# Moving four of the 26 embedding tables from the one-hot matmul path to indirect-DMA gathers with Vector-engine sums, and shortening the index split on GpSimd

A Trainium2 kernel in raw Bass, reviewed for correctness before it was run.

## The reference

~~~python
import numpy as np
import jax
import jax.numpy as jnp
def _softmax(x, axis=-1):
    return jax.nn.softmax(x, axis=axis)
def _gelu(x):
    return jax.nn.gelu(x, approximate=True)
def _silu(x):
    return jax.nn.silu(x)
def _sigmoid(x):
    return jax.nn.sigmoid(x)
def _layernorm(x, axis=-1, eps=1e-05):
    m = jnp.mean(x, axis=axis, keepdims=True)
    v = jnp.var(x, axis=axis, keepdims=True)
    return (x - m) / jnp.sqrt(v + eps)
def _scatter_add(tgt, idx, src, axis=0):
    return tgt.at[idx].add(src)
def _segment_sum(src, seg, n):
    return jax.ops.segment_sum(src, seg, n)
kernel_name = 'mk_rec_standalone_d1_rec_r8_f362c4'
def setup_inputs(seed: int=0):
    np.random.seed(seed)
    _w = jnp.asarray
    def _rec_inputs():
        import jax
        import jax.numpy as jnp
        _rk = jax.random.key(seed)
        r_dense_features = -0.000520686 + 1.00062 * jax.random.normal(jax.random.fold_in(_rk, 1), (512, 512), jnp.float32)
        r_sparse_features = jax.random.randint(jax.random.fold_in(_rk, 2), (26, 512, 50), 0, 12500, jnp.int32)
        return (r_dense_features, r_sparse_features)
    r_dense_features, r_sparse_features = _rec_inputs()
    def _L0_rec_setup():
        import jax, jax.numpy as jnp
        import numpy as np
        NUM_TABLES = 26
        NUM_EMB = 12500
        EMB_DIM = 64
        DENSE_DIM = 512
        BATCH = 512
        BAG = 50
        HIDDEN_OUT = 512
        def _mlp(x, w1, b1, w2, b2):
            h = jax.nn.relu(x @ w1.T + b1)
            return jax.nn.relu(h @ w2.T + b2)
        key = jax.random.key(seed)
        ks = jax.random.split(key, 12)
        dense_features = jax.random.normal(ks[0], (BATCH, DENSE_DIM), dtype=jnp.float32)
        sparse_features = jax.random.randint(ks[1], (NUM_TABLES, BATCH, BAG), 0, NUM_EMB, dtype=jnp.int64)
        emb_tables = jax.random.normal(ks[2], (NUM_TABLES, NUM_EMB, EMB_DIM), dtype=jnp.float32) * 0.01
        d_w1 = jax.random.normal(ks[3], (DENSE_DIM, DENSE_DIM), dtype=jnp.float32) * (1.0 / np.sqrt(DENSE_DIM))
        d_b1 = jnp.zeros((DENSE_DIM,), dtype=jnp.float32)
        d_w2 = jax.random.normal(ks[4], (EMB_DIM, DENSE_DIM), dtype=jnp.float32) * (1.0 / np.sqrt(DENSE_DIM))
        d_b2 = jnp.zeros((EMB_DIM,), dtype=jnp.float32)
        feat_dim = EMB_DIM * NUM_TABLES + EMB_DIM
        o_w1 = jax.random.normal(ks[5], (HIDDEN_OUT, feat_dim), dtype=jnp.float32) * (1.0 / np.sqrt(feat_dim))
        o_b1 = jnp.zeros((HIDDEN_OUT,), dtype=jnp.float32)
        o_w2 = jax.random.normal(ks[6], (1, HIDDEN_OUT), dtype=jnp.float32) * (1.0 / np.sqrt(HIDDEN_OUT))
        o_b2 = jnp.zeros((1,), dtype=jnp.float32)
        return dict(dense_features=dense_features, sparse_features=sparse_features, emb_tables=emb_tables, d_w1=d_w1, d_b1=d_b1, d_w2=d_w2, d_b2=d_b2, o_w1=o_w1, o_b1=o_b1, o_w2=o_w2, o_b2=o_b2)
    _L0_rec_all = _L0_rec_setup()
    _L0_rec_in = {k: v for k, v in _L0_rec_all.items() if k in ('emb_tables', 'd_w1', 'd_b1', 'd_w2', 'd_b2', 'o_w1', 'o_b1', 'o_w2', 'o_b2')}
    del _L0_rec_all
    return {'r_dense_features': r_dense_features, 'r_sparse_features': r_sparse_features, 'L0_rec_emb_tables': _L0_rec_in['emb_tables'], 'L0_rec_d_w1': _L0_rec_in['d_w1'], 'L0_rec_d_b1': _L0_rec_in['d_b1'], 'L0_rec_d_w2': _L0_rec_in['d_w2'], 'L0_rec_d_b2': _L0_rec_in['d_b2'], 'L0_rec_o_w1': _L0_rec_in['o_w1'], 'L0_rec_o_b1': _L0_rec_in['o_b1'], 'L0_rec_o_w2': _L0_rec_in['o_w2'], 'L0_rec_o_b2': _L0_rec_in['o_b2']}
def reference(r_dense_features, r_sparse_features, L0_rec_emb_tables, L0_rec_d_w1, L0_rec_d_b1, L0_rec_d_w2, L0_rec_d_b2, L0_rec_o_w1, L0_rec_o_b1, L0_rec_o_w2, L0_rec_o_b2):
    import jax
    import jax.numpy as jnp
    def _L0_rec_ref(dense_features, sparse_features, emb_tables, d_w1, d_b1, d_w2, d_b2, o_w1, o_b1, o_w2, o_b2):
        import jax, jax.numpy as jnp
        import numpy as np
        NUM_TABLES = 26
        NUM_EMB = 12500
        EMB_DIM = 64
        DENSE_DIM = 512
        BATCH = 512
        BAG = 50
        HIDDEN_OUT = 512
        def _mlp(x, w1, b1, w2, b2):
            h = jax.nn.relu(x @ w1.T + b1)
            return jax.nn.relu(h @ w2.T + b2)
        dense_x = _mlp(dense_features, d_w1, d_b1, d_w2, d_b2)
        pooled = jax.vmap(lambda tbl, idx: jnp.take(tbl, idx, axis=0).sum(axis=1))(emb_tables, sparse_features)
        B = dense_features.shape[0]
        emb_x = jnp.transpose(pooled, (1, 0, 2)).reshape(B, -1)
        features = jnp.concatenate([dense_x, emb_x], axis=1)
        logits = _mlp(features, o_w1, o_b1, o_w2, o_b2)
        return logits
    y = _L0_rec_ref(r_dense_features, r_sparse_features, L0_rec_emb_tables, L0_rec_d_w1, L0_rec_d_b1, L0_rec_d_w2, L0_rec_d_b2, L0_rec_o_w1, L0_rec_o_b1, L0_rec_o_w2, L0_rec_o_b2)
    return y
_drawn_inputs = setup_inputs
def setup_inputs(seed=0):
    import zlib
    import numpy as np
    out = dict(_drawn_inputs(seed))
    spreads = {'L0_rec_d_b1': (0.0, 0.1), 'L0_rec_d_b2': (0.0, 0.1), 'L0_rec_o_b1': (0.0, 0.1)}
    factors = {}
    for name, (base, spread) in spreads.items():
        noise = np.random.default_rng([zlib.crc32(name.encode()), seed]).standard_normal(out[name].shape)
        drawn = base * np.exp(spread * noise) if base else spread * noise
        out[name] = jnp.asarray(drawn.astype(out[name].dtype))
    for name, factor in factors.items():
        out[name] = (out[name] * factor).astype(out[name].dtype)
    return out
~~~

## The kernel before

This version passed the check below.

~~~python
from contextlib import ExitStack
import concourse.bass as bass
from concourse import mybir
def embedding_bag_mlp_program(nc, dense_T, bag_index, tables, d_w1T, d_b1, d_w2T, d_b2,
                              o_w1T, o_b1, o_w2T, o_b2, logits):
    fp32, bf16 = mybir.dt.float32, mybir.dt.bfloat16
    ALU = mybir.AluOpType
    ACT = mybir.ActivationFunctionType
    AX = mybir.AxisListType
    P = 128
    T, V, E = tables.shape
    DD, B = dense_T.shape
    HID = o_w1T.shape[1]
    BAG = 50
    ROWS = -(-V // P)
    LAST = V - (P - 1) * ROWS
    HALF = P // 2
    SLOT = P
    NSLOT = B // SLOT
    PAIRS = SLOT // 2
    GROUP = 512 // ROWS
    CHUNK = 2 * GROUP
    GROUPS = [(q, min(GROUP, PAIRS - q)) for q in range(0, PAIRS, GROUP)]
    CHUNKS = [(q, min(CHUNK, PAIRS - q)) for q in range(0, PAIRS, CHUNK)]
    NC, NG = len(CHUNKS), len(GROUPS)
    AHEAD = 2
    PIECES = 7
    PW = ROWS // PIECES * E
    PIECE_AT = {(1, 1): 0, (1, 4): 1, (2, 0): 2, (2, 3): 3, (2, 5): 4, (3, 1): 5, (3, 4): 6}
    MAGIC = 1.5 * 2.0 ** 23
    KD, KH, KF = DD // P, HID // P, T * E // P
    assert ROWS % PIECES == 0 and T % 2 == 0 and NSLOT % 2 == 0 and NSLOT * NC % 2 == 0
    assert NSLOT * NG % 2 == 0 and BAG <= HALF
    ctx = ExitStack()
    with ctx:
        def sb(name, shape, dt):
            return ctx.enter_context(nc.sbuf_tensor(name, shape, dt))
        def pb(name, shape, dt=fp32):
            return ctx.enter_context(nc.psum_tensor(name, shape, dt))
        def sem(name):
            return ctx.enter_context(nc.semaphore(name))
        tab = [sb(f"table{i}", [P, ROWS * E], fp32) for i in range(2)]
        res = [sb(f"residual{i}", [P, ROWS * E], fp32) for i in range(2)]
        counts = [sb(f"counts{i}", [P, SLOT * ROWS], bf16) for i in range(2)]
        oh_hi = [sb(f"onehot_hi{i}", [P, CHUNK, P], bf16) for i in range(2)]
        oh_lo = [sb(f"onehot_lo{i}", [P, CHUNK, ROWS], bf16) for i in range(2)]
        pooled = sb("pooled", [P, NSLOT * T * E], fp32)
        idx = [sb(f"bag_index{i}", [P, B // 2], fp32) for i in range(2)]
        hi2 = [sb(f"hi_twice{i}", [P, B // 2, 2], bf16) for i in range(2)]
        lo2 = [sb(f"lo_twice{i}", [P, B // 2, 2], bf16) for i in range(2)]
        quot, hi_f = (sb(n, [P, B // 2], fp32) for n in ("quotient", "hi_float"))
        inv_rows = sb("inverse_rows", [P, 1], fp32)
        ramp = sb("ramp", [P, P], bf16)
        ident = sb("ident", [P, P], fp32)
        part_sum = [sb(f"part_sum{i}", [P, E], fp32) for i in range(2)]
        dense_x = sb("dense_x", [E, B], fp32)
        b_d1 = sb("bias_d1", [P, KH], fp32)
        b_d2 = sb("bias_d2", [E, 1], fp32)
        b_o1 = sb("bias_o1", [P, KH], fp32)
        b_o2 = sb("bias_o2", [1, 1], fp32)
        w_o2 = sb("weight_o2", [P, KH], fp32)
        out_row = hi_f[0:1, :], quot[0:1, :]
        parts = [x[:, :].bitcast(bf16) for x in tab]
        parts_h = [x.rearrange("p (w h) -> p w h", h=2) for x in parts]
        res_h = [x[:, :].bitcast(bf16).rearrange("p (w h) -> p w h", h=2) for x in res]
        pooled_s = pooled[:, :].rearrange("p (s f) -> p s f", s=NSLOT)
        xT = res[1][:, 0:KD * B].rearrange("p (k n) -> p k n", k=KD)
        w_d1 = res[1][:, KD * B:KD * (B + HID)].rearrange("p (k n) -> p k n", k=KD)
        w_d2 = res[1][:, KD * (B + HID):KD * (B + HID) + KH * E].rearrange("p (k n) -> p k n", k=KH)
        h_d = pooled[:, 0:KH * B].rearrange("p (k n) -> p k n", k=KH)
        KW = (ROWS * E) // HID
        w_a = tab[0][:, 0:KW * HID].rearrange("p (k n) -> p k n", k=KW)
        w_b = res[0][:, 0:(KF - KW) * HID].rearrange("p (k n) -> p k n", k=KF - KW)
        w_dense = res[0][0:E, (KF - KW) * HID:(KF - KW + 1) * HID]
        h_o = res[1][:, 0:KH * B].rearrange("p (k n) -> p k n", k=KH)
        KC = (KF + 1) // 2
        feat = [counts[k // KC][:, :].bitcast(fp32)[:, (k % KC) * B:(k % KC + 1) * B] for k in range(KF)]
        w_feat = [w_a[:, k, :] if k < KW else w_b[:, k - KW, :] for k in range(KF)]
        ps_cnt = [pb(f"ps_counts{i}", [P, 2, 512]) for i in range(2)]
        ps_acc = [pb(f"ps_pooled{i}", [P, 512]) for i in range(2)]
        ps_mlp = [pb(f"ps_mlp{i}", [P, 512]) for i in range(2)]
        constants = sem("constants")
        tails_zero = sem("tails_zero")
        table_loaded = [sem(f"table_loaded{i}") for i in range(2)]
        index_loaded = [sem(f"index_loaded{i}") for i in range(2)]
        index_split = sem("index_split")
        onehot_ready = sem("onehot_ready")
        group_ready = sem("group_ready")
        counts_ready = sem("counts_ready")
        residual_ready = sem("residual_ready")
        parts_ready = sem("parts_ready")
        slot_done = sem("slot_done")
        reduced = sem("reduced")
        acc_free = sem("acc_free")
        dense_loaded = sem("dense_loaded")
        weights_loaded = sem("weights_loaded")
        mlp_ready = sem("mlp_ready")
        mlp_used = sem("mlp_used")
        feat_ready = sem("feat_ready")
        feat_used = [sem(f"feat_used{i}") for i in range(2)]
        out_stored = sem("out_stored")
        GT, CT = NSLOT * NG, NSLOT * NC
        LOADS = 3 * 16
        LOOPS = T // 2 - 1
        def groups_before(s, c):
            return s * NG + min(2 * c, NG)
        block = ctx.enter_context(nc.Block())
        @block.sync
        def _(sp):
            def load_table(t, i):
                for p0, p1 in ((0, 112), (112, P - 1)):
                    sp.dma_start(tab[i][p0:p1, :],
                                 tables[t, p0 * ROWS:p1 * ROWS, :].rearrange("(p r) e -> p (r e)", r=ROWS)
                                 ).then_inc(table_loaded[i], 16)
                sp.dma_start(tab[i][P - 1:P, 0:LAST * E],
                             tables[t, (P - 1) * ROWS:V, :].rearrange("(p r) e -> p (r e)", p=1)
                             ).then_inc(table_loaded[i], 16)
            sp.wait_ge(tails_zero, 2)
            load_table(0, 0)
            with nc.allow_non_contiguous_dma(reason="bias columns, once"):
                for dst, src in ((xT, dense_T.rearrange("(k p) n -> p k n", p=P)),
                                 (w_d1, d_w1T.rearrange("(k p) n -> p k n", p=P)),
                                 (w_d2, d_w2T.rearrange("(k p) n -> p k n", p=P)),
                                 (b_d1[:, :], d_b1.rearrange("(k p) -> p k", p=P)),
                                 (b_d2[:, :], d_b2.rearrange("(p n) -> p n", n=1)),
                                 (b_o1[:, :], o_b1.rearrange("(k p) -> p k", p=P)),
                                 (b_o2[:, :], o_b2.rearrange("(p n) -> p n", n=1)),
                                 (w_o2[:, :], o_w2T.rearrange("(k p) n -> p (k n)", p=P))):
                    sp.dma_start(dst, src).then_inc(dense_loaded, 16)
            load_table(1, 1)
            with sp.Fori(0, LOOPS) as u:
                sp.wait_ge(slot_done, u * (2 * NSLOT) + NSLOT)
                load_table(u * 2 + 2, 0)
                sp.wait_ge(slot_done, u * (2 * NSLOT) + 2 * NSLOT)
                load_table(u * 2 + 3, 1)
            sp.wait_ge(slot_done, (T - 1) * NSLOT)
            for dst, src in ((w_a, o_w1T[E:E + KW * P, :].rearrange("(k p) n -> p k n", p=P)),
                             (w_b, o_w1T[E + KW * P:, :].rearrange("(k p) n -> p k n", p=P)),
                             (w_dense, o_w1T[0:E, :])):
                sp.dma_start(dst, src).then_inc(weights_loaded, 16)
            sp.wait_ge(mlp_used, 2 * KH + 3)
            for h in range(2):
                sp.dma_start(logits[h * (B // 2):(h + 1) * (B // 2), :].rearrange("b n -> n b"), out_row[h]
                             ).then_inc(out_stored, 16)
            sp.wait_ge(out_stored, 32)
        @block.gpsimd
        def _(pool):
            nc.gpsimd.iota(ramp[:, :], pattern=[[1, P]], base=0, channel_multiplier=0,
                           allow_small_or_imprecise_dtypes=True).then_inc(constants, 1)
            nc.gpsimd.memset(ident[:, :], 0.0).then_inc(constants, 1)
            pool.wait_ge(constants, 2)
            nc.gpsimd.affine_select(out=ident[:, :], in_=ident[:, :], compare_op=ALU.not_equal, fill=1.0,
                                    base=0, pattern=[[-1, P]], channel_multiplier=1).then_inc(constants, 1)
            nc.gpsimd.memset(inv_rows[:, :], 1.0 / ROWS)
            pool.drain()
            def load_index(t, i):
                pool.dma_start(idx[i][:, :], bag_index[t, :, :]).then_inc(index_loaded[i], 16)
            def split_index(t, i, turn, load):
                two = [P, B // 2, 2]
                pool.wait_ge(index_loaded[i], turn * 16 + 16)
                nc.gpsimd.tensor_tensor(quot[:, :], idx[i][:, :], inv_rows[:, :].broadcast_to([P, B // 2]), ALU.mult)
                pool.drain()
                nc.gpsimd.tensor_scalar(hi_f[:, :], quot[:, :], -(ROWS - 1) / (2.0 * ROWS), None, ALU.add)
                pool.drain()
                nc.gpsimd.tensor_scalar(quot[:, :], hi_f[:, :], MAGIC, None, ALU.add)
                pool.drain()
                nc.gpsimd.tensor_scalar(hi_f[:, :], quot[:, :], -MAGIC, None, ALU.add)
                pool.drain()
                nc.gpsimd.tensor_scalar(quot[:, :], hi_f[:, :], -float(ROWS), None, ALU.mult)
                pool.drain()
                if not (isinstance(t, int) and t < 2):
                    pool.wait_ge(onehot_ready, t * CT - CT)
                nc.gpsimd.tensor_tensor(lo2[i][:, :, :], idx[i][:, :].unsqueeze(2).broadcast_to(two),
                                        quot[:, :].unsqueeze(2).broadcast_to(two), ALU.add
                                        ).then_inc(index_split, 1)
                nc.gpsimd.tensor_copy(hi2[i][:, :, :], hi_f[:, :].unsqueeze(2).broadcast_to(two)
                                      ).then_inc(index_split, 1)
                pool.drain()
                if load:
                    load_index(t + 2, i)
            load_index(0, 0)
            load_index(1, 1)
            split_index(0, 0, 0, True)
            split_index(1, 1, 0, True)
            with pool.Fori(1, LOOPS) as u:
                split_index(u * 2, 0, u, True)
                split_index(u * 2 + 1, 1, u, True)
            split_index(T - 2, 0, LOOPS, False)
            split_index(T - 1, 1, LOOPS, False)
        @block.vector
        def _(dve):
            def onehots(t, i, n):
                k, c = divmod(n, NC)
                q0, m = CHUNKS[c]
                if n == 0:
                    dve.wait_ge(index_split, t * 2 + 2)
                if n >= 2 or not isinstance(t, int) or t >= 1:
                    dve.wait_ge(group_ready, t * GT + groups_before(*divmod(n - 1, NC)))
                col = k * PAIRS + q0
                for dst, src, w in ((oh_hi[n % 2], hi2[i], P), (oh_lo[n % 2], lo2[i], ROWS)):
                    shape = [P, m, w // 2, 2]
                    last = nc.vector.tensor_tensor(
                        dst[:, 0:m, :].rearrange("p m (w two) -> p m w two", two=2),
                        src[:, col:col + m, :].unsqueeze(2).broadcast_to(shape),
                        ramp[:, 0:w].rearrange("p (w two) -> p w two", two=2).unsqueeze(1).broadcast_to(shape),
                        ALU.is_equal)
                last.then_inc(onehot_ready, 1)
            def residual(t, i, x, turn):
                if x == 0:
                    dve.wait_ge(table_loaded[i], turn * LOADS + LOADS)
                w = slice(x * PW, (x + 1) * PW)
                nc.vector.tensor_tensor(res[i][:, w], tab[i][:, w], parts_h[i][:, w, 1], ALU.subtract
                                        ).then_inc(residual_ready, 1)
            def last_part(t, i, x):
                w = slice(x * PW, (x + 1) * PW)
                dve.wait_ge(residual_ready, t * PIECES + x + 1)
                nc.vector.tensor_tensor(parts_h[i][:, w, 0], res[i][:, w], res_h[i][:, w, 1], ALU.subtract
                                        ).then_inc(parts_ready, 1)
            def pool_slot(t, k):
                s = t * NSLOT + k
                acc = ps_acc[k % 2]
                dve.wait_ge(slot_done, s + 1)
                nc.vector.tensor_reduce(part_sum[k % 2][:, :], acc[:, 0:2 * E].rearrange("p (e h) -> p e h", h=2),
                                        AX.X, ALU.add).then_inc(reduced, 1)
                dve.wait_ge(reduced, s + 1)
                nc.vector.tensor_tensor(pooled_s[:, k, bass.ds(t * E, E)], part_sum[k % 2][:, :], acc[:, 2 * E:3 * E],
                                        ALU.add).then_inc(acc_free, 1)
            def table(t, i, turn_next, last):
                for k in range(NSLOT):
                    for p in range(NC):
                        n = (k + 1) * NC + AHEAD + p
                        x = None if last else PIECE_AT.get((k, p))
                        if x is not None:
                            residual(t + 1, 1 - i, x, turn_next)
                        if n < CT:
                            onehots(t, i, n)
                        elif not last:
                            onehots(t + 1, 1 - i, n - CT)
                        if x is not None:
                            last_part(t + 1, 1 - i, x)
                    pool_slot(t, k)
            nc.vector.memset(part_sum[0][:, :], 0.0).then_inc(acc_free, 2)
            for i in range(2):
                nc.vector.memset(tab[i][96:P, LAST * E:], 0.0).then_inc(tails_zero, 1)
            dve.wait_ge(constants, 1)
            for n in range(NC + AHEAD):
                onehots(0, 0, n)
                if n >= AHEAD:
                    residual(0, 0, n - AHEAD, 0)
                    last_part(0, 0, n - AHEAD)
            dve.wait_ge(mlp_used, KH + 1)
            with dve.Fori(0, LOOPS) as u:
                table(u * 2, 0, u, False)
                table(u * 2 + 1, 1, u + 1, False)
            table(T - 2, 0, LOOPS, False)
            table(T - 1, 1, None, True)
            for k in range(1, KF, 2):
                dve.wait_ge(feat_ready, k + 1)
                nc.vector.tensor_copy(feat[k], ps_mlp[1][:, :]).then_inc(feat_used[1], 1)
        @block.scalar
        def _(act):
            def copy_counts(t, n):
                k, g = divmod(n, NG)
                q0, m = GROUPS[g]
                out = counts[k % 2][:, :].rearrange("p (h x) -> p h x", h=2)
                act.wait_ge(group_ready, t * GT + n + 1)
                nc.scalar.activation(out[:, :, q0 * ROWS:(q0 + m) * ROWS], ps_cnt[n % 2][:, :, 0:m * ROWS],
                                     ACT.Copy).then_inc(counts_ready, 1)
            def relu(dst, ps, bias, n):
                act.wait_ge(mlp_ready, n)
                nc.scalar.activation(dst, ps, ACT.Relu, bias=bias).then_inc(mlp_used, 1)
            def table(t, last):
                for n in range(NG, GT):
                    copy_counts(t, n)
                if not last:
                    for n in range(NG):
                        copy_counts(t + 1, n)
            for n in range(NG):
                copy_counts(0, n)
            act.wait_ge(dense_loaded, 8 * 16)
            for m in range(KH):
                relu(h_d[:, m, :], ps_mlp[m % 2][:, :], b_d1[:, m:m + 1], m + 1)
            relu(dense_x[:, :], ps_mlp[KH % 2][0:E, :], b_d2[:, :], KH + 1)
            with act.Fori(0, LOOPS) as u:
                table(u * 2, False)
                table(u * 2 + 1, False)
            table(T - 2, False)
            table(T - 1, True)
            for k in range(0, KF, 2):
                act.wait_ge(feat_ready, k + 1)
                nc.scalar.activation(feat[k], ps_mlp[0][:, :], ACT.Copy).then_inc(feat_used[0], 1)
            for m in range(KH):
                relu(h_o[:, m, :], ps_mlp[m % 2][:, :], b_o1[:, m:m + 1], KH + 1 + m + 1)
            for h in range(2):
                relu(out_row[h], ps_mlp[KH % 2][0:1, h * (B // 2):(h + 1) * (B // 2)], b_o2[:, :], 2 * KH + 2)
        @block.tensor
        def _(pe):
            def count_group(t, n):
                k, g = divmod(n, NG)
                q0, m = GROUPS[g]
                c = g // 2
                ch = k * NC + c
                pe.wait_ge(onehot_ready, t * CT + ch + 1)
                if n >= 2 or not isinstance(t, int) or t >= 1:
                    pe.wait_ge(counts_ready, t * GT + n - 1)
                for q in range(m):
                    for h in range(2):
                        j = slice(h * HALF, h * HALF + BAG)
                        x = q0 + q - CHUNKS[c][0]
                        last = nc.tensor.matmul(ps_cnt[n % 2][:, h, q * ROWS:(q + 1) * ROWS],
                                                oh_hi[ch % 2][j, x, :], oh_lo[ch % 2][j, x, :],
                                                start=True, stop=True)
                last.then_inc(group_ready, 1)
            def accumulate(t, i, k, l0, l1):
                acc = ps_acc[k % 2]
                cnt = counts[k % 2][:, :].rearrange("p (b l) -> p b l", l=ROWS)
                if l0 == 0:
                    if k == 0:
                        pe.wait_ge(parts_ready, t * PIECES + PIECES)
                    pe.wait_ge(counts_ready, t * GT + (k + 1) * NG)
                    pe.wait_ge(acc_free, t * NSLOT + k + 1)
                for l in range(l0, l1):
                    e = slice(l * E, (l + 1) * E)
                    nc.tensor.matmul(acc[:, 0:2 * E], cnt[:, :, l], parts[i][:, 2 * l * E:2 * (l + 1) * E],
                                     start=(l == 0), stop=(l == ROWS - 1), skip_group_check=True)
                    last = nc.tensor.matmul(acc[:, 2 * E:3 * E], cnt[:, :, l], res_h[i][:, e, 1],
                                            start=False, stop=(l == ROWS - 1), skip_group_check=True)
                if l1 == ROWS:
                    last.then_inc(slot_done, 1)
            def table(t, i, last):
                for k in range(NSLOT):
                    for g in range(NG):
                        n = (k + 1) * NG + g
                        if n < GT:
                            count_group(t, n)
                        elif not last:
                            count_group(t + 1, n - GT)
                        accumulate(t, i, k, g * ROWS // NG, (g + 1) * ROWS // NG)
            def layer(ps, lhs, rhs, n):
                if n >= 3:
                    pe.wait_ge(mlp_used, n - 2)
                for k, (a, b) in enumerate(zip(lhs, rhs)):
                    last = nc.tensor.matmul(ps, a, b, start=(k == 0), stop=(k == len(lhs) - 1))
                last.then_inc(mlp_ready, 1)
            for n in range(NG):
                count_group(0, n)
            pe.wait_ge(dense_loaded, 8 * 16)
            for m in range(KH):
                layer(ps_mlp[m % 2][:, :], [w_d1[:, k, m * P:(m + 1) * P] for k in range(KD)],
                      [xT[:, k, :] for k in range(KD)], m + 1)
            pe.wait_ge(mlp_used, KH)
            layer(ps_mlp[KH % 2][0:E, :], [w_d2[:, k, :] for k in range(KH)],
                  [h_d[:, k, :] for k in range(KH)], KH + 1)
            with pe.Fori(0, LOOPS) as u:
                table(u * 2, 0, False)
                table(u * 2 + 1, 1, False)
            table(T - 2, 0, False)
            table(T - 1, 1, True)
            pe.wait_ge(acc_free, T * NSLOT + 2)
            pe.wait_ge(constants, 3)
            pe.wait_ge(mlp_used, KH + 1)
            for k in range(KF):
                if k >= 2:
                    pe.wait_ge(feat_used[k % 2], k // 2)
                for s in range(NSLOT):
                    last = nc.tensor.transpose(ps_mlp[k % 2][:, s * P:(s + 1) * P],
                                               pooled_s[:, s, k * P:(k + 1) * P], ident[:, :])
                last.then_inc(feat_ready, 1)
            pe.wait_ge(weights_loaded, 3 * 16)
            pe.wait_ge(feat_used[0], (KF + 1) // 2)
            pe.wait_ge(feat_used[1], KF // 2)
            for m in range(KH):
                c = slice(m * P, (m + 1) * P)
                layer(ps_mlp[m % 2][:, :], [w_dense[:, c]] + [w[:, c] for w in w_feat],
                      [dense_x[:, :]] + feat, KH + 1 + m + 1)
            pe.wait_ge(mlp_used, 2 * KH + 1)
            layer(ps_mlp[KH % 2][0:1, :], [w_o2[:, k:k + 1] for k in range(KH)],
                  [h_o[:, k, :] for k in range(KH)], 2 * KH + 2)
def kernel(r_dense_features, r_sparse_features, L0_rec_emb_tables, L0_rec_d_w1, L0_rec_d_b1, L0_rec_d_w2,
           L0_rec_d_b2, L0_rec_o_w1, L0_rec_o_b1, L0_rec_o_w2, L0_rec_o_b2):
    import concourse.bacc as bacc
    import numpy as np
    from concourse.bass_utils import run_bass_kernel_spmd
    a = np.asarray
    sparse = a(r_sparse_features)
    tables, batch, bag = sparse.shape
    by_pair = sparse.reshape(tables, batch // 128, 2, 64, bag).transpose(0, 2, 4, 1, 3)
    by_pair = np.pad(by_pair, ((0, 0), (0, 0), (0, 64 - bag), (0, 0), (0, 0)))
    arrays = {
        "dense_T": a(r_dense_features).T,
        "bag_index": by_pair.reshape(tables, 128, batch // 2),
        "tables": a(L0_rec_emb_tables),
        "d_w1T": a(L0_rec_d_w1).T,
        "d_b1": a(L0_rec_d_b1),
        "d_w2T": a(L0_rec_d_w2).T,
        "d_b2": a(L0_rec_d_b2),
        "o_w1T": a(L0_rec_o_w1).T,
        "o_b1": a(L0_rec_o_b1),
        "o_w2T": a(L0_rec_o_w2).T,
        "o_b2": a(L0_rec_o_b2),
    }
    arrays = {n: np.ascontiguousarray(x) for n, x in arrays.items()}
    nc = bacc.Bacc("TRN2", target_bir_lowering=False, num_devices=1)
    args = [nc.dram_tensor(n, x.shape, mybir.dt.from_np(x.dtype), kind="ExternalInput").ap()
            for n, x in arrays.items()]
    out = nc.dram_tensor("logits", (batch, 1), mybir.dt.float32, kind="ExternalOutput").ap()
    embedding_bag_mlp_program(nc, *args, out)
    r = run_bass_kernel_spmd(nc, [arrays], core_ids=[0])
    return r.results[0]["logits"]
~~~

## The change

The kernel pools 22 tables through one-hot counts and matmuls as before. It pools the last four with row gathers that GpSimd issues beside that work: ten steps, each fetching five bag entries per batch element per table into a two-deep buffer. The Vector engine reduces each gathered buffer and adds the sum into the `pooled` columns of those tables, which are zeroed first. Index splitting on GpSimd drops from five arithmetic passes to four by fusing multiply and add, and the tensor engine has four fewer tables to work through.

~~~diff
--- before.py
+++ after.py
@@ -1,15 +1,17 @@
 from contextlib import ExitStack
 import concourse.bass as bass
 from concourse import mybir
-def embedding_bag_mlp_program(nc, dense_T, bag_index, tables, d_w1T, d_b1, d_w2T, d_b2,
+def embedding_bag_mlp_program(nc, dense_T, bag_index, gather_index, tables, d_w1T, d_b1, d_w2T, d_b2,
                               o_w1T, o_b1, o_w2T, o_b2, logits):
-    fp32, bf16 = mybir.dt.float32, mybir.dt.bfloat16
+    fp32, bf16, i32 = mybir.dt.float32, mybir.dt.bfloat16, mybir.dt.int32
     ALU = mybir.AluOpType
     ACT = mybir.ActivationFunctionType
     AX = mybir.AxisListType
     P = 128
-    T, V, E = tables.shape
+    ALL, V, E = tables.shape
+    STEPS, G, _, GN = gather_index.shape
+    T = ALL - G
     DD, B = dense_T.shape
     HID = o_w1T.shape[1]
     BAG = 50
     ROWS = -(-V // P)
@@ -26,12 +28,15 @@
     AHEAD = 2
     PIECES = 7
     PW = ROWS // PIECES * E
     PIECE_AT = {(1, 1): 0, (1, 4): 1, (2, 0): 2, (2, 3): 3, (2, 5): 4, (3, 1): 5, (3, 4): 6}
+    SUM_AT = {(1, 0): 0, (3, 0): 1}
     MAGIC = 1.5 * 2.0 ** 23
-    KD, KH, KF = DD // P, HID // P, T * E // P
+    KD, KH, KF = DD // P, HID // P, ALL * E // P
+    GJ = GN // NSLOT
     assert ROWS % PIECES == 0 and T % 2 == 0 and NSLOT % 2 == 0 and NSLOT * NC % 2 == 0
     assert NSLOT * NG % 2 == 0 and BAG <= HALF
+    assert G == 4 and STEPS * GJ == BAG and STEPS == T // 2 - 1
     ctx = ExitStack()
     with ctx:
         def sb(name, shape, dt):
             return ctx.enter_context(nc.sbuf_tensor(name, shape, dt))
@@ -43,14 +48,19 @@
         res = [sb(f"residual{i}", [P, ROWS * E], fp32) for i in range(2)]
         counts = [sb(f"counts{i}", [P, SLOT * ROWS], bf16) for i in range(2)]
         oh_hi = [sb(f"onehot_hi{i}", [P, CHUNK, P], bf16) for i in range(2)]
         oh_lo = [sb(f"onehot_lo{i}", [P, CHUNK, ROWS], bf16) for i in range(2)]
-        pooled = sb("pooled", [P, NSLOT * T * E], fp32)
+        pooled = sb("pooled", [P, NSLOT * ALL * E], fp32)
         idx = [sb(f"bag_index{i}", [P, B // 2], fp32) for i in range(2)]
         hi2 = [sb(f"hi_twice{i}", [P, B // 2, 2], bf16) for i in range(2)]
         lo2 = [sb(f"lo_twice{i}", [P, B // 2, 2], bf16) for i in range(2)]
         quot, hi_f = (sb(n, [P, B // 2], fp32) for n in ("quotient", "hi_float"))
-        inv_rows = sb("inverse_rows", [P, 1], fp32)
+        minus_mid = sb("minus_mid_row", [P, 1], fp32)
+        g_raw = [sb(f"gather_index{i}", [P, GN], i32) for i in range(2)]
+        g_row = [sb(f"gather_row{i}", [P, GN], i32) for i in range(2)]
+        g_base = sb("gather_base", [P, G, GN], i32)
+        g_buf = [sb(f"gathered_rows{i}", [P, NSLOT, GJ, E], fp32) for i in range(2)]
+        g_sum = [sb(f"gathered_sum{i}", [P, NSLOT, E], fp32) for i in range(2)]
         ramp = sb("ramp", [P, P], bf16)
         ident = sb("ident", [P, P], fp32)
         part_sum = [sb(f"part_sum{i}", [P, E], fp32) for i in range(2)]
         dense_x = sb("dense_x", [E, B], fp32)
@@ -91,8 +101,12 @@
         parts_ready = sem("parts_ready")
         slot_done = sem("slot_done")
         reduced = sem("reduced")
         acc_free = sem("acc_free")
+        g_loaded = [sem(f"gather_index_loaded{i}") for i in range(2)]
+        gathered = [sem(f"gathered{i}") for i in range(2)]
+        g_summed = sem("gather_summed")
+        g_zero = sem("gather_zero")
         dense_loaded = sem("dense_loaded")
         weights_loaded = sem("weights_loaded")
         mlp_ready = sem("mlp_ready")
         mlp_used = sem("mlp_used")
@@ -150,44 +164,69 @@
             nc.gpsimd.memset(ident[:, :], 0.0).then_inc(constants, 1)
             pool.wait_ge(constants, 2)
             nc.gpsimd.affine_select(out=ident[:, :], in_=ident[:, :], compare_op=ALU.not_equal, fill=1.0,
                                     base=0, pattern=[[-1, P]], channel_multiplier=1).then_inc(constants, 1)
-            nc.gpsimd.memset(inv_rows[:, :], 1.0 / ROWS)
+            nc.gpsimd.memset(minus_mid[:, :], -(ROWS - 1) / 2.0)
+            nc.gpsimd.iota(g_base[:, :, :], pattern=[[V, G], [0, GN]], base=T * V, channel_multiplier=0)
             pool.drain()
             def load_index(t, i):
                 pool.dma_start(idx[i][:, :], bag_index[t, :, :]).then_inc(index_loaded[i], 16)
             def split_index(t, i, turn, load):
                 two = [P, B // 2, 2]
                 pool.wait_ge(index_loaded[i], turn * 16 + 16)
-                nc.gpsimd.tensor_tensor(quot[:, :], idx[i][:, :], inv_rows[:, :].broadcast_to([P, B // 2]), ALU.mult)
-                pool.drain()
-                nc.gpsimd.tensor_scalar(hi_f[:, :], quot[:, :], -(ROWS - 1) / (2.0 * ROWS), None, ALU.add)
-                pool.drain()
-                nc.gpsimd.tensor_scalar(quot[:, :], hi_f[:, :], MAGIC, None, ALU.add)
-                pool.drain()
-                nc.gpsimd.tensor_scalar(hi_f[:, :], quot[:, :], -MAGIC, None, ALU.add)
-                pool.drain()
-                nc.gpsimd.tensor_scalar(quot[:, :], hi_f[:, :], -float(ROWS), None, ALU.mult)
+                nc.gpsimd.tensor_tensor(quot[:, :], idx[i][:, :], minus_mid[:, :].broadcast_to([P, B // 2]), ALU.add)
+                pool.drain()
+                nc.gpsimd.tensor_scalar(hi_f[:, :], quot[:, :], 1.0 / ROWS, MAGIC, ALU.mult, ALU.add)
+                pool.drain()
+                nc.gpsimd.tensor_scalar(quot[:, :], hi_f[:, :], -MAGIC, 1.0, ALU.add, ALU.mult)
+                pool.drain()
+                nc.gpsimd.tensor_scalar(hi_f[:, :], quot[:, :], -float(ROWS), 0.0, ALU.mult, ALU.add)
                 pool.drain()
                 if not (isinstance(t, int) and t < 2):
                     pool.wait_ge(onehot_ready, t * CT - CT)
                 nc.gpsimd.tensor_tensor(lo2[i][:, :, :], idx[i][:, :].unsqueeze(2).broadcast_to(two),
-                                        quot[:, :].unsqueeze(2).broadcast_to(two), ALU.add
+                                        hi_f[:, :].unsqueeze(2).broadcast_to(two), ALU.add
                                         ).then_inc(index_split, 1)
-                nc.gpsimd.tensor_copy(hi2[i][:, :, :], hi_f[:, :].unsqueeze(2).broadcast_to(two)
+                nc.gpsimd.tensor_copy(hi2[i][:, :, :], quot[:, :].unsqueeze(2).broadcast_to(two)
                                       ).then_inc(index_split, 1)
                 pool.drain()
                 if load:
                     load_index(t + 2, i)
+            def load_gather_index(step, g):
+                pool.dma_start(g_raw[g % 2][:, :], gather_index[step, g, :, :]).then_inc(g_loaded[g % 2], 16)
+            def gather(step, g, load):
+                h = g % 2
+                n = step * G + g
+                pool.wait_ge(g_loaded[h], step * (8 * G) + (g // 2 + 1) * 16)
+                if g >= 2 or not isinstance(step, int) or step >= 1:
+                    pool.wait_ge(g_summed, n - 1)
+                nc.gpsimd.tensor_tensor(g_row[h][:, :], g_raw[h][:, :], g_base[:, g, :], ALU.add)
+                pool.drain()
+                if load:
+                    load_gather_index(*((step, g + 2) if g < 2 else (step + 1, g - 2)))
+                for x in range(GN):
+                    s_, j = divmod(x, GJ)
+                    nc.gpsimd.indirect_dma_start(g_buf[h][:, s_, j, :], None, tables.rearrange("t v e -> (t v) e"),
+                                                 bass.IndirectOffsetOnAxis(g_row[h][:, x:x + 1], 0)
+                                                 ).then_inc(gathered[h], 16)
             load_index(0, 0)
             load_index(1, 1)
+            load_gather_index(0, 0)
+            load_gather_index(0, 1)
             split_index(0, 0, 0, True)
             split_index(1, 1, 0, True)
-            with pool.Fori(1, LOOPS) as u:
-                split_index(u * 2, 0, u, True)
-                split_index(u * 2 + 1, 1, u, True)
-            split_index(T - 2, 0, LOOPS, False)
-            split_index(T - 1, 1, LOOPS, False)
+            gather(0, 0, True)
+            def beside(u, last):
+                for i in range(2):
+                    gather(u, 2 * i + 1, not (last and i == 1))
+                    if i == 0:
+                        gather(u, 2, not last)
+                    elif not last:
+                        gather(u + 1, 0, True)
+                    split_index(u * 2 + i + 2, i, u + 1, not last)
+            with pool.Fori(0, STEPS - 1) as u:
+                beside(u, False)
+            beside(STEPS - 1, True)
         @block.vector
         def _(dve):
             def onehots(t, i, n):
                 k, c = divmod(n, NC)
@@ -224,11 +263,22 @@
                                         AX.X, ALU.add).then_inc(reduced, 1)
                 dve.wait_ge(reduced, s + 1)
                 nc.vector.tensor_tensor(pooled_s[:, k, bass.ds(t * E, E)], part_sum[k % 2][:, :], acc[:, 2 * E:3 * E],
                                         ALU.add).then_inc(acc_free, 1)
-            def table(t, i, turn_next, last):
+            def sum_gathered(step, g):
+                h = g % 2
+                n = step * G + g
+                f = slice((T + g) * E, (T + g + 1) * E)
+                dve.wait_ge(gathered[h], step * (8 * G * GN) + (g // 2 + 1) * (16 * GN))
+                nc.vector.tensor_reduce(g_sum[h][:, :, :], g_buf[h][:, :, :, :].rearrange("p s j e -> p s e j"),
+                                        AX.X, ALU.add).then_inc(g_summed, 1)
+                dve.wait_ge(g_summed, n + 1)
+                nc.vector.tensor_tensor(pooled_s[:, :, f], pooled_s[:, :, f], g_sum[h][:, :, :], ALU.add)
+            def table(t, i, turn_next, last, step):
                 for k in range(NSLOT):
                     for p in range(NC):
+                        if step is not None and (k, p) in SUM_AT:
+                            sum_gathered(step, 2 * i + SUM_AT[k, p])
                         n = (k + 1) * NC + AHEAD + p
                         x = None if last else PIECE_AT.get((k, p))
                         if x is not None:
                             residual(t + 1, 1 - i, x, turn_next)
@@ -241,20 +291,22 @@
                     pool_slot(t, k)
             nc.vector.memset(part_sum[0][:, :], 0.0).then_inc(acc_free, 2)
             for i in range(2):
                 nc.vector.memset(tab[i][96:P, LAST * E:], 0.0).then_inc(tails_zero, 1)
+            nc.vector.memset(pooled_s[:, :, T * E:], 0.0).then_inc(g_zero, 1)
+            dve.wait_ge(g_zero, 1)
             dve.wait_ge(constants, 1)
             for n in range(NC + AHEAD):
                 onehots(0, 0, n)
                 if n >= AHEAD:
                     residual(0, 0, n - AHEAD, 0)
                     last_part(0, 0, n - AHEAD)
             dve.wait_ge(mlp_used, KH + 1)
             with dve.Fori(0, LOOPS) as u:
-                table(u * 2, 0, u, False)
-                table(u * 2 + 1, 1, u + 1, False)
-            table(T - 2, 0, LOOPS, False)
-            table(T - 1, 1, None, True)
+                table(u * 2, 0, u, False, u)
+                table(u * 2 + 1, 1, u + 1, False, u)
+            table(T - 2, 0, LOOPS, False, None)
+            table(T - 1, 1, None, True, None)
             for k in range(1, KF, 2):
                 dve.wait_ge(feat_ready, k + 1)
                 nc.vector.tensor_copy(feat[k], ps_mlp[1][:, :]).then_inc(feat_used[1], 1)
         @block.scalar
@@ -385,11 +437,15 @@
     sparse = a(r_sparse_features)
     tables, batch, bag = sparse.shape
     by_pair = sparse.reshape(tables, batch // 128, 2, 64, bag).transpose(0, 2, 4, 1, 3)
     by_pair = np.pad(by_pair, ((0, 0), (0, 0), (0, 64 - bag), (0, 0), (0, 0)))
+    gathered, steps = 4, 10
+    by_step = sparse[tables - gathered:].reshape(gathered, batch // 128, 128, steps, bag // steps)
+    by_step = by_step.transpose(3, 0, 2, 1, 4).reshape(steps, gathered, 128, -1)
     arrays = {
         "dense_T": a(r_dense_features).T,
         "bag_index": by_pair.reshape(tables, 128, batch // 2),
+        "gather_index": by_step,
         "tables": a(L0_rec_emb_tables),
         "d_w1T": a(L0_rec_d_w1).T,
         "d_b1": a(L0_rec_d_b1),
         "d_w2T": a(L0_rec_d_w2).T,
~~~

## The check

The check is the build for the chip, then a run in the instruction-level simulator with its race detector on. The run must end, and the outputs must be finite and agree with the reference within bounds. The ways it can end:

A. it passes
B. a data race: two accesses to the same memory (SBUF, PSUM or DRAM) that nothing orders, a PSUM bank conflict among them
C. a semaphore race: a wait that different increments can meet, or an increment or clear that is not ordered with a wait and can change what the wait sees
D. deadlock or hang: instructions wait on each other for ever, whether the build finds the cycle, the simulator stops, or the run times out
E. NaN or inf turns up in an output or on the way
F. wrong values: finite, but they differ from the reference by more than the check allows
G. a read of memory that was never written or still holds another tile's data, or an access out of bounds
H. the build refuses the kernel: no space, an operand or instruction that the hardware rules do not allow, or a check of the builder such as low-precision accumulation
I. the chip stops the program with an error

## The review, before the run

Numbers: ALL=26, T=22, G=4, STEPS=LOOPS=10, GN=20, GJ=5, ROWS=98, NC=7, NG=13, CT=28, KF=13. All asserts hold.

**Space.** SBUF comes to about 210.9 thousand bytes per partition, against about 212,992 usable (208 KiB). It is tight but fits.

**Gather semaphores.** `gathered[h]` gains 2×20×16 = 640 per step, matching `step * (8 * G * GN)`. Each wait takes a full batch of 320. Gather n waits for `g_summed` ≥ n-1, so the sum of n-2 has finished before `g_buf[h]` and `g_row[h]` are rewritten. Only one batch per semaphore is ever in flight. `g_loaded[h]` gains 32 per step, and the reload of `g_raw[h]` follows the `pool.drain()`. The wait is for zero at u=0, g=1, which is harmless.

**Deadlock.** Gather (u,1) needs sum (u-1,3), and gather (u,2) needs sum (u,0) from table 2u at k=1. Split 2u+2 needs the one-hots of table 2u, and the Vector engine first wants that split in table 2u+1 at k=2, p=5. Gather (u,3) needs sum (u,1) from table 2u at k=3. Every wait points backwards. The last trip, `beside(9, True)`, splits tables 20 and 21 and loads nothing extra.

**Indices.** `by_step` puts batch s*128+p at partition p, column s*5+j, matching `divmod(x, GJ)`. The base is 275000 + 12500g, so the largest row is 324999 of 325000. The int32 add is exact.

**Index split.** (idx-48.5)/98 stays within 0.495 of hi, so the MAGIC rounding is right. `hi2` now reads `quot` and `lo2` reads `hi_f`, consistently. Drains separate the passes.

**Vector-engine order.** The reduce is followed by a wait on `g_summed` ≥ n+1 before `g_sum` is read. The add has no increment, but later increments on this in-order engine cover it. The final `acc_free` ≥ T*NSLOT+2 orders it before the transposes.

**Initial value of the accumulated columns.** This place deserves the least trust. `nc.vector.memset(pooled_s[:, :, T * E:], 0.0)` runs at the start of the Vector stream, before `dve.wait_ge(mlp_used, KH + 1)`. But `pooled` is also scratch for the dense MLP: `h_d = pooled[:, 0:KH * B]`, flat columns 0 to 2047.

A slot is now ALL*E = 1664 columns, and T*E = 1408. Slot 0's gathered columns are therefore flat 1408 to 1663, all inside `h_d`. Columns 1408–1535 are `h_d[:, 2, 384:512]`, and 1536–1663 are `h_d[:, 3, 0:128]`. Slot 1's begin at 3072, so slots 1 to 3 are clear.

ScalarE writes those columns with `relu(h_d[:, m, :], ...)` after the memset. The order is fixed: memset, `g_zero`, one-hots, `onehot_ready`, PE, `mlp_ready`, ScalarE. `mlp_used` then orders the ScalarE writes and PE reads before the table loop. So there is no race, and the bytes are written and finite.

Nothing zeroes them again. `pool_slot` overwrites only columns below T*E in each slot, whereas `sum_gathered` does `pooled_s[:, :, f] + g_sum`. Before the change every `pooled` column was assigned outright after the MLP, so the alias was harmless.

For batch rows 0 to 127, all 256 features of tables 22 to 25 hold hidden activations plus the right sum. The activations have rms about 0.7; the right sums have about 0.01·√50 = 0.07. The spurious hidden-layer term is about √(256·0.5/1728) ≈ 0.27, larger than the honest pre-activation of about 0.15. A quarter of the logits go visibly wrong.

A memset that follows the `mlp_used` wait would be one cure.

**Build.** The reduce input has three free dimensions and the dtypes agree. The indirect call matches the documented operand order.

Chances: A 3%, B 2%, C 1%, D 1%, E 1%, F 88%, G 1%, H 3%, I 0%.
Forecast: F

## The result

The version gave wrong values.

~~~text
output 0 (512, 1): relative error 1.011e+00 (under 2e-2 is asked for); farthest at (114, 0): 0.68245929479599 for 0.0846913605928421
~~~

## The repair

A later version passed the same check. Against the failing version:

~~~diff
--- before.py
+++ after.py
@@ -54,9 +54,9 @@
         hi2 = [sb(f"hi_twice{i}", [P, B // 2, 2], bf16) for i in range(2)]
         lo2 = [sb(f"lo_twice{i}", [P, B // 2, 2], bf16) for i in range(2)]
         quot, hi_f = (sb(n, [P, B // 2], fp32) for n in ("quotient", "hi_float"))
-        minus_mid = sb("minus_mid_row", [P, 1], fp32)
+        step_const = sb("step_constants", [P, 5], fp32)
         g_raw = [sb(f"gather_index{i}", [P, GN], i32) for i in range(2)]
-        g_row = [sb(f"gather_row{i}", [P, GN], i32) for i in range(2)]
+        g_row = [sb(f"gather_row{i}", [P, GN], i32) for i in range(G)]
         g_base = sb("gather_base", [P, G, GN], i32)
         g_buf = [sb(f"gathered_rows{i}", [P, NSLOT, GJ, E], fp32) for i in range(2)]
         g_sum = [sb(f"gathered_sum{i}", [P, NSLOT, E], fp32) for i in range(2)]
@@ -77,7 +77,7 @@
         xT = res[1][:, 0:KD * B].rearrange("p (k n) -> p k n", k=KD)
         w_d1 = res[1][:, KD * B:KD * (B + HID)].rearrange("p (k n) -> p k n", k=KD)
         w_d2 = res[1][:, KD * (B + HID):KD * (B + HID) + KH * E].rearrange("p (k n) -> p k n", k=KH)
-        h_d = pooled[:, 0:KH * B].rearrange("p (k n) -> p k n", k=KH)
+        h_d = pooled_s[:, 0:KH, 0:B]
         KW = (ROWS * E) // HID
         w_a = tab[0][:, 0:KW * HID].rearrange("p (k n) -> p k n", k=KW)
         w_b = res[0][:, 0:(KF - KW) * HID].rearrange("p (k n) -> p k n", k=KF - KW)
@@ -93,6 +93,7 @@
         tails_zero = sem("tails_zero")
         table_loaded = [sem(f"table_loaded{i}") for i in range(2)]
         index_loaded = [sem(f"index_loaded{i}") for i in range(2)]
+        index_steps = sem("index_steps")
         index_split = sem("index_split")
         onehot_ready = sem("onehot_ready")
         group_ready = sem("group_ready")
@@ -104,7 +105,8 @@
         acc_free = sem("acc_free")
         g_loaded = [sem(f"gather_index_loaded{i}") for i in range(2)]
         gathered = [sem(f"gathered{i}") for i in range(2)]
-        g_summed = sem("gather_summed")
+        rows_ready = sem("rows_ready")
+        g_free = sem("gather_buffer_free")
         g_zero = sem("gather_zero")
         dense_loaded = sem("dense_loaded")
         weights_loaded = sem("weights_loaded")
@@ -165,64 +167,80 @@
             pool.wait_ge(constants, 2)
             nc.gpsimd.affine_select(out=ident[:, :], in_=ident[:, :], compare_op=ALU.not_equal, fill=1.0,
                                     base=0, pattern=[[-1, P]], channel_multiplier=1).then_inc(constants, 1)
-            nc.gpsimd.memset(minus_mid[:, :], -(ROWS - 1) / 2.0)
+            for c, v in enumerate((-(ROWS - 1) / 2.0, 1.0 / ROWS, MAGIC, -MAGIC, -float(ROWS))):
+                nc.gpsimd.memset(step_const[:, c:c + 1], v)
             nc.gpsimd.iota(g_base[:, :, :], pattern=[[V, G], [0, GN]], base=T * V, channel_multiplier=0)
             pool.drain()
             def load_index(t, i):
                 pool.dma_start(idx[i][:, :], bag_index[t, :, :]).then_inc(index_loaded[i], 16)
-            def split_index(t, i, turn, load):
-                two = [P, B // 2, 2]
+            def split_index(t, i, turn):
+                one, two = [P, B // 2], [P, B // 2, 2]
                 pool.wait_ge(index_loaded[i], turn * 16 + 16)
-                nc.gpsimd.tensor_tensor(quot[:, :], idx[i][:, :], minus_mid[:, :].broadcast_to([P, B // 2]), ALU.add)
-                pool.drain()
-                nc.gpsimd.tensor_scalar(hi_f[:, :], quot[:, :], 1.0 / ROWS, MAGIC, ALU.mult, ALU.add)
-                pool.drain()
-                nc.gpsimd.tensor_scalar(quot[:, :], hi_f[:, :], -MAGIC, 1.0, ALU.add, ALU.mult)
-                pool.drain()
-                nc.gpsimd.tensor_scalar(hi_f[:, :], quot[:, :], -float(ROWS), 0.0, ALU.mult, ALU.add)
-                pool.drain()
+                if not (isinstance(t, int) and t < 1):
+                    pool.wait_ge(index_split, t * 2)
+                src, n = idx[i], t * 5
+                for c, (dst, op) in enumerate(((quot, ALU.add), (hi_f, ALU.mult), (quot, ALU.add),
+                                               (hi_f, ALU.add), (quot, ALU.mult))):
+                    if c > 0:
+                        pool.wait_ge(index_steps, n + c)
+                    nc.gpsimd.tensor_tensor(dst[:, :], src[:, :], step_const[:, c:c + 1].broadcast_to(one), op
+                                            ).then_inc(index_steps, 1)
+                    src = dst
                 if not (isinstance(t, int) and t < 2):
                     pool.wait_ge(onehot_ready, t * CT - CT)
+                pool.wait_ge(index_steps, n + 5)
                 nc.gpsimd.tensor_tensor(lo2[i][:, :, :], idx[i][:, :].unsqueeze(2).broadcast_to(two),
-                                        hi_f[:, :].unsqueeze(2).broadcast_to(two), ALU.add
+                                        quot[:, :].unsqueeze(2).broadcast_to(two), ALU.add
                                         ).then_inc(index_split, 1)
-                nc.gpsimd.tensor_copy(hi2[i][:, :, :], quot[:, :].unsqueeze(2).broadcast_to(two)
+                nc.gpsimd.tensor_copy(hi2[i][:, :, :], hi_f[:, :].unsqueeze(2).broadcast_to(two)
                                       ).then_inc(index_split, 1)
-                pool.drain()
-                if load:
-                    load_index(t + 2, i)
             def load_gather_index(step, g):
                 pool.dma_start(g_raw[g % 2][:, :], gather_index[step, g, :, :]).then_inc(g_loaded[g % 2], 16)
-            def gather(step, g, load):
+            def rows(step, g, tables_split):
+                step, g = (step, g) if g < G else (step + 1, g - G)
+                n = step * G + g
+                if tables_split is not None:
+                    pool.wait_ge(index_split, tables_split * 2)
+                if not (isinstance(step, int) and n == 0):
+                    pool.wait_ge(rows_ready, n)
+                    pool.wait_ge(g_free, n)
+                pool.wait_ge(g_loaded[g % 2], step * (8 * G) + (g // 2 + 1) * 16)
+                nc.gpsimd.tensor_tensor(g_row[g][:, :], g_raw[g % 2][:, :], g_base[:, g, :], ALU.add
+                                        ).then_inc(rows_ready, 1)
+            def gather(step, g):
                 h = g % 2
-                n = step * G + g
-                pool.wait_ge(g_loaded[h], step * (8 * G) + (g // 2 + 1) * 16)
-                if g >= 2 or not isinstance(step, int) or step >= 1:
-                    pool.wait_ge(g_summed, n - 1)
-                nc.gpsimd.tensor_tensor(g_row[h][:, :], g_raw[h][:, :], g_base[:, g, :], ALU.add)
-                pool.drain()
-                if load:
-                    load_gather_index(*((step, g + 2) if g < 2 else (step + 1, g - 2)))
                 for x in range(GN):
                     s_, j = divmod(x, GJ)
                     nc.gpsimd.indirect_dma_start(g_buf[h][:, s_, j, :], None, tables.rearrange("t v e -> (t v) e"),
-                                                 bass.IndirectOffsetOnAxis(g_row[h][:, x:x + 1], 0)
+                                                 bass.IndirectOffsetOnAxis(g_row[g][:, x:x + 1], 0)
                                                  ).then_inc(gathered[h], 16)
+            def batch(step, g, tables_split=None, index=None, left=G):
+                if g + 1 < left:
+                    rows(step, g + 1, tables_split)
+                else:
+                    pool.wait_ge(rows_ready, STEPS * G)
+                    pool.wait_ge(g_free, STEPS * G)
+                if g + 2 < left:
+                    load_gather_index(*((step, g + 2) if g + 2 < G else (step + 1, g + 2 - G)))
+                if index is not None:
+                    load_index(*index)
+                gather(step, g)
             load_index(0, 0)
             load_index(1, 1)
             load_gather_index(0, 0)
             load_gather_index(0, 1)
-            split_index(0, 0, 0, True)
-            split_index(1, 1, 0, True)
-            gather(0, 0, True)
+            split_index(0, 0, 0)
+            split_index(1, 1, 0)
+            rows(0, 0, 2)
+            batch(0, 0, 2, (2, 0), 2 * G)
             def beside(u, last):
+                left = G if last else 2 * G
                 for i in range(2):
-                    gather(u, 2 * i + 1, not (last and i == 1))
-                    if i == 0:
-                        gather(u, 2, not last)
-                    elif not last:
-                        gather(u + 1, 0, True)
-                    split_index(u * 2 + i + 2, i, u + 1, not last)
+                    t = u * 2 + i
+                    batch(u, 2 * i + 1, t + 2, None if last and i else (t + 3, 1 - i), left)
+                    if 2 * i + 2 < left:
+                        batch(*((u, 2) if i == 0 else (u + 1, 0)), left=left if i == 0 else G)
+                    split_index(t + 2, i, u + 1)
             with pool.Fori(0, STEPS - 1) as u:
                 beside(u, False)
             beside(STEPS - 1, True)
@@ -270,8 +288,8 @@
                 f = slice((T + g) * E, (T + g + 1) * E)
                 dve.wait_ge(gathered[h], step * (8 * G * GN) + (g // 2 + 1) * (16 * GN))
                 nc.vector.tensor_reduce(g_sum[h][:, :, :], g_buf[h][:, :, :, :].rearrange("p s j e -> p s e j"),
-                                        AX.X, ALU.add).then_inc(g_summed, 1)
-                dve.wait_ge(g_summed, n + 1)
+                                        AX.X, ALU.add).then_inc(g_free, 1)
+                dve.wait_ge(g_free, n + 3)
                 nc.vector.tensor_tensor(pooled_s[:, :, f], pooled_s[:, :, f], g_sum[h][:, :, :], ALU.add)
             def table(t, i, turn_next, last, step):
                 for k in range(NSLOT):
@@ -293,6 +311,7 @@
             for i in range(2):
                 nc.vector.memset(tab[i][96:P, LAST * E:], 0.0).then_inc(tails_zero, 1)
             nc.vector.memset(pooled_s[:, :, T * E:], 0.0).then_inc(g_zero, 1)
+            nc.vector.memset(part_sum[1][:, :], 0.0).then_inc(g_free, 2)
             dve.wait_ge(g_zero, 1)
             dve.wait_ge(constants, 1)
             for n in range(NC + AHEAD):
~~~

## Which parts matter

Each of these was run through the same check:

- only the part of the repair at lines 80 to 96 (from `h_d = pooled[:, 0:KH * B].rearrange("p (k n) -> p k n", k=KH)`) of the failing version: passed the check

## Why

**The fault.** Two kinds of use share bytes of `pooled`. The Vector stream zeroes the columns of the gathered tables with `nc.vector.memset(pooled_s[:, :, T * E:], 0.0)`, near its start and ahead of `dve.wait_ge(mlp_used, KH + 1)`. The dense MLP keeps its hidden layer in `h_d = pooled[:, 0:KH * B]`, flat columns 0 to 2047.

With ALL=26, T=22 and E=64, one slot is 1664 columns wide and T*E is 1408. The zeroed columns of slot 0 are therefore flat 1408 to 1663, inside `h_d`. Flat 1408–1535 is `h_d[:, 2, 384:512]`, and 1536–1663 is `h_d[:, 3, 0:128]`. The zeroed columns of slot 1 begin at 1664+1408 = 3072, so slots 1 to 3 are clear of it.

**Order of events.**
- Vector zeroes the columns, then builds the first one-hots.
- TensorE waits on `onehot_ready` for its first count groups and only then runs the dense layers, which raise `mlp_ready`.
- ScalarE waits on `mlp_ready` and writes `relu(h_d[:, m, :], ...)`. The writes for m=2 and m=3 cover all 256 zeroed columns of slot 0.
- Vector passes `mlp_used` and enters the table loop. `sum_gathered` then does `pooled_s[:, :, f] + g_sum` over ten steps and never assigns a starting value.

In slot 0 the first step of each gathered table thus adds to hidden activations instead of zero. `pool_slot` cannot repair this, because in each slot it writes only columns t*E to (t+1)*E - 1 for t < T, all below T*E. All accesses are ordered and all bytes are written and finite, so only the comparison objects.

Slot 0 holds batch rows 0 to 127. The tool's farthest element, `(114, 0)`, lies there, and its two values differ by about 0.6. In the earlier version `pool_slot` assigned every column of `pooled` after the MLP, so the overlap was harmless.

**The repair.** The line that matters is `h_d = pooled_s[:, 0:KH, 0:B]`. KH and NSLOT are both 4, so each 512-wide hidden block now sits in columns 0 to 511 of its own slot, below 1408. The zeroes survive the MLP, and `pool_slot` later assigns the columns that `h_d` did use. This is a cure, since no use of the gathered columns by the dense MLP remains.

The run of the part at lines 80 to 96 passed. As printed, that range holds the `h_d` line and the declaration `index_steps = sem("index_steps")`. Nothing in the failing version uses that semaphore.

The rest of the repair has nothing to do with this failure. That covers `step_const`, the five-pass `split_index`, the four `g_row` tiles, `rows_ready`, `g_free`, the reworked `rows` and `batch`, and the memset of `part_sum[1]`. The failing version's fused index split, drains and gather semaphores passed with the partial repair.

**Not settled.** The message names one element only, so how many logits were wrong is not shown. Moving the memset together with its `dve.wait_ge(g_zero, 1)` behind `dve.wait_ge(mlp_used, KH + 1)` should also work by the same argument, but is not run; moving the memset alone would leave the Vector stream waiting on `g_zero` before the instruction that raises it.

## On a chip

A chip should give wrong logits from the same cause, and nothing in this fault raises an error: the semaphores put the zeroing before the hidden-layer writes and those before the accumulation, so the fault does not depend on timing. This rests on the code; no chip run is shown.

## The review in hindsight

The forecast was right in letter and cause. The step that decided it was to expand both views of `pooled` into flat columns: "Slot 0's gathered columns are therefore flat 1408 to 1663, all inside `h_d`". It then asked whether anything zeroes them after ScalarE writes there, and compared the plain assignment in `pool_slot` with the read-modify-write in `sum_gathered`.

It also showed that the accesses are ordered, which rules out a race, and that the bytes are written, which rules out an uninitialised read. The place it predicted, batch rows 0 to 127, contains the tool's farthest element.

One sentence is misplaced. "The wait is for zero at u=0, g=1" stands after the lines on `g_loaded`, whose wait there is for 16. It is true only of the `g_summed` wait, where n-1 is 0. The size estimate is rough, and the message does not confirm that a quarter of the logits were wrong. The remedy it named, a later memset, is a different one from the repair and was not run.

## What to carry to other kernels

When a change turns a plain assignment into an accumulation, the initial value becomes part of the contract: list every other view of that buffer and check that none is written over the accumulated columns between the zeroing and the first add. Expand aliased views into flat offsets with the new strides, because scratch that was harmless under overwriting can land on the new accumulator columns. Correct semaphore order does not help here: the wrong value is written and read in a fully ordered way, and only the comparison with the reference shows it.
